# A change to a kernel

A Trainium2 kernel in Tile for eight cores. Each change is traced through the code before it is run; then its result is given, and at the end why.

## The reference

~~~python
import numpy as np
import jax
import jax.numpy as jnp
def _softmax(x, axis=-1):
    return jax.nn.softmax(x, axis=axis)
def _gelu(x):
    return jax.nn.gelu(x, approximate=True)
def _silu(x):
    return jax.nn.silu(x)
def _sigmoid(x):
    return jax.nn.sigmoid(x)
def _layernorm(x, axis=-1, eps=1e-05):
    m = jnp.mean(x, axis=axis, keepdims=True)
    v = jnp.var(x, axis=axis, keepdims=True)
    return (x - m) / jnp.sqrt(v + eps)
def _scatter_add(tgt, idx, src, axis=0):
    return tgt.at[idx].add(src)
def _segment_sum(src, seg, n):
    return jax.ops.segment_sum(src, seg, n)
kernel_name = 'mk_macaron_d1_jaxref_r4_12f82f'
def setup_float32(seed: int=0):
    np.random.seed(seed)
    _w = jnp.asarray
    def _L0_attn_setup():
        import jax, jax.numpy as jnp
        import numpy as np
        import math
        B, T, E, H = (4, 512, 256, 16)
        D = E // H
        rng = jax.random.key(0)
        k1, k2, k3, k4, k5 = jax.random.split(rng, 5)
        scale_w = 1.0 / math.sqrt(E)
        return {'query': jax.random.normal(k1, (B, T, E), jnp.float32), 'key': jax.random.normal(k2, (B, T, E), jnp.float32), 'value': jax.random.normal(k3, (B, T, E), jnp.float32), 'in_proj_weight': jax.random.normal(k4, (3 * E, E), jnp.float32) * scale_w, 'out_proj_weight': jax.random.normal(k5, (E, E), jnp.float32) * scale_w}
    _L0_attn_in = _L0_attn_setup()
    def _L0_ffn_setup():
        import jax, jax.numpy as jnp
        import numpy as np
        E = 8
        K = 2
        D = 256
        B, N = (4, 1024)
        DC = 128
        key = jax.random.key(0)
        ks = jax.random.split(key, 6)
        x = jax.random.normal(ks[0], (B, N, D), jnp.float32)
        cond = jax.random.normal(ks[1], (B, N, DC), jnp.float32)
        mask = jnp.ones((B, N), jnp.float32)
        W_shared = jax.random.normal(ks[2], (D, D), jnp.float32) * 0.02
        W_expert = jax.random.normal(ks[3], (D, D), jnp.float32) * 0.02
        W_gate = jax.random.normal(ks[4], (D, E - 1), jnp.float32) * 0.02
        bias = jnp.zeros((D,), jnp.float32)
        return dict(x=x, cond=cond, mask=mask, W_shared=W_shared, W_expert=W_expert, W_gate=W_gate, bias=bias)
    _L0_ffn_in = _L0_ffn_setup()
    _d = {'L0_attn_query': _L0_attn_in['query'], 'L0_attn_key': _L0_attn_in['key'], 'L0_attn_value': _L0_attn_in['value'], 'L0_attn_in_proj_weight': _L0_attn_in['in_proj_weight'], 'L0_attn_out_proj_weight': _L0_attn_in['out_proj_weight'], 'L0_ffn_cond': _L0_ffn_in['cond'], 'L0_ffn_mask': _L0_ffn_in['mask'], 'L0_ffn_W_shared': _L0_ffn_in['W_shared'], 'L0_ffn_W_expert': _L0_ffn_in['W_expert'], 'L0_ffn_W_gate': _L0_ffn_in['W_gate'], 'L0_ffn_bias': _L0_ffn_in['bias']}
    _x0 = _d['L0_attn_query']
    _d['L0_attn_query'] = jax.random.normal(jax.random.fold_in(jax.random.key(0), 1), (8, 1024, 256), dtype=_x0.dtype)
    del _x0
    return _d
def reference_float32(L0_attn_query, L0_attn_key, L0_attn_value, L0_attn_in_proj_weight, L0_attn_out_proj_weight, L0_ffn_cond, L0_ffn_mask, L0_ffn_W_shared, L0_ffn_W_expert, L0_ffn_W_gate, L0_ffn_bias):
    def _L0_attn_ref(query, key, value, in_proj_weight, out_proj_weight):
        import jax, jax.numpy as jnp
        import numpy as np
        import math
        B, T, E, H = (4, 512, 256, 16)
        D = E // H
        b, t, e = query.shape
        qkv = jnp.einsum('bte,fe->btf', query, in_proj_weight).reshape(b, t, 3, H, D)
        q = jnp.transpose(qkv[:, :, 0], (0, 2, 1, 3))
        k = jnp.transpose(qkv[:, :, 1], (0, 2, 1, 3))
        v = jnp.transpose(qkv[:, :, 2], (0, 2, 1, 3))
        q = q / math.sqrt(D)
        scores = jnp.einsum('bhqd,bhkd->bhqk', q, k)
        pos = jnp.arange(t)
        causal = pos[:, None] >= pos[None, :]
        scores = jnp.where(causal[None, None], scores, jnp.float32(-jnp.inf))
        attn = jax.nn.softmax(scores, axis=-1)
        out = jnp.einsum('bhqk,bhkd->bhqd', attn, v)
        out = jnp.transpose(out, (0, 2, 1, 3)).reshape(b, t, e)
        out = jnp.einsum('bte,fe->btf', out, out_proj_weight)
        return out
    def _L0_ffn_ref(x, cond, mask, W_shared, W_expert, W_gate, bias):
        import jax, jax.numpy as jnp
        import numpy as np
        E = 8
        K = 2
        D = 256
        B, N = (4, 1024)
        DC = 128
        b, n, d = x.shape
        T = b * n
        xf = x.reshape(T, d)
        scores = jax.nn.softmax(xf @ W_gate, axis=-1)
        expert_weights, _ = jax.lax.top_k(scores, K)
        expert_weights = expert_weights / expert_weights.sum(-1, keepdims=True)
        expert_indices = (jnp.arange(T * K) % E).reshape(T, K)
        te = expert_indices.reshape(-1)
        w = expert_weights.reshape(-1)
        capacity = K * T // E
        order = jnp.argsort(te, stable=True)
        sorted_e = te[order]
        hist = jnp.bincount(te, length=E)
        starts = jnp.concatenate([jnp.zeros((1,), hist.dtype), jnp.cumsum(hist)[:-1]])
        pos = jnp.arange(T * K) - starts[sorted_e]
        valid = pos < capacity
        dest = jnp.where(valid, sorted_e * capacity + pos, E * capacity)
        tok = order // K
        gathered = jnp.zeros((E * capacity + 1, d), x.dtype).at[dest].set(xf[tok])
        gathered = gathered[:-1]
        y = gathered @ W_expert.T
        contrib = w[order][:, None] * y[jnp.minimum(dest, E * capacity - 1)]
        moe_out = jnp.zeros((T, d), x.dtype).at[tok].add(jnp.where(valid[:, None], contrib, 0.0))
        shared = xf @ W_shared.T
        out = (shared + moe_out + bias).reshape(b, n, d)
        return out
    x = L0_attn_query
    x = x + 0.5 * _L0_ffn_ref(_layernorm(x, axis=-1), L0_ffn_cond, L0_ffn_mask, L0_ffn_W_shared, L0_ffn_W_expert, L0_ffn_W_gate, L0_ffn_bias)
    x = x + _L0_attn_ref(_layernorm(x, axis=-1), L0_attn_key, L0_attn_value, L0_attn_in_proj_weight, L0_attn_out_proj_weight)
    x = x + 0.5 * _L0_ffn_ref(_layernorm(x, axis=-1), L0_ffn_cond, L0_ffn_mask, L0_ffn_W_shared, L0_ffn_W_expert, L0_ffn_W_gate, L0_ffn_bias)
    return x
_drawn_inputs = setup_float32
def setup_float32(seed=0):
    import zlib
    import numpy as np
    out = dict(_drawn_inputs(seed))
    spreads = {'L0_ffn_bias': (0.0, 0.1)}
    factors = {}
    for name, (base, spread) in spreads.items():
        noise = np.random.default_rng([zlib.crc32(name.encode()), seed]).standard_normal(out[name].shape)
        drawn = base * np.exp(spread * noise) if base else spread * noise
        out[name] = jnp.asarray(drawn.astype(out[name].dtype))
    for name, factor in factors.items():
        out[name] = (out[name] * factor).astype(out[name].dtype)
    return out
def setup_inputs():
    return {k: jnp.asarray(v).astype(jnp.bfloat16) for k, v in setup_float32(0).items()}
def reference(**inputs):
    out = reference_float32(**{k: v.astype(jnp.float32) for k, v in inputs.items()})
    return jax.tree.map(lambda v: v.astype(jnp.bfloat16), out)
~~~

## The kernel

This version passes the check below.

~~~python
from concourse import mybir
import concourse.bass as bass
F32 = mybir.dt.float32
BF = mybir.dt.bfloat16
I32 = mybir.dt.int32
U16 = mybir.dt.uint16
ALU = mybir.AluOpType
ACTF = mybir.ActivationFunctionType
AX = mybir.AxisListType
PE = mybir.EngineType.PE
LIMIT = 64.0
SCALE = 0.25
EPS = 1e-5
NT = 8
H = 16
VW = 17
CHECK_AFTER = 3
EARLY = 10
O_BANK = 6
def input_shard_spec():
    return {"L0_attn_query": (("core_a", "core_b", "hbm"), None, None)}
def kernel(tc, ins, outs):
    nc = tc.nc
    x_in = ins["L0_attn_query"]
    out = outs[0]
    with (
        tc.sbuf_pool(name="const", bufs=1) as cp,
        tc.sbuf_pool(name="work", bufs=3) as wp,
        tc.sbuf_pool(name="probs", bufs=6) as pp,
        tc.psum_pool(name="psum", bufs=1) as psp,
    ):
        x_sb = cp.tile([128, NT, 256], BF, name="x_sb")
        xv = x_in[0].rearrange("(t p) e -> p t e", p=128)
        xT = cp.tile([128, 2, NT * 128], BF, name="xT")
        wsT = cp.tile([128, 2, 256], BF, name="wsT")
        weT = cp.tile([128, 2, 256], BF, name="weT")
        wiT = cp.tile([128, 2, 768], BF, name="wiT")
        woT = cp.tile([128, 2, 256], BF, name="woT")
        hb = cp.tile([128, 256], BF, name="hb")
        nc.scalar.dma_start(out=x_sb[:, 0:2, :], in_=xv[:, 0:2, :])
        nc.sync.dma_start_transpose(out=wsT[:], in_=ins["L0_ffn_W_shared"][:, :])
        nc.sync.dma_start_transpose(out=weT[:], in_=ins["L0_ffn_W_expert"][:, :])
        nc.scalar.dma_start(out=hb[:], in_=ins["L0_ffn_bias"].rearrange("(o e) -> o e", o=1).to_broadcast([128, 256]))
        nc.scalar.dma_start(out=x_sb[:, 2:8, :], in_=xv[:, 2:8, :])
        nc.sync.dma_start_transpose(out=wiT[:], in_=ins["L0_attn_in_proj_weight"][:, :])
        nc.sync.dma_start_transpose(out=xT[:, :, 256:1024], in_=x_in[0, 256:1024, :])
        nc.sync.dma_start_transpose(out=woT[:], in_=ins["L0_attn_out_proj_weight"][:, :])
        ident = cp.tile([128, 128], BF, name="ident")
        cofs = cp.tile([128, 128], BF, name="cofs")
        cdia = cp.tile([128, 128], BF, name="cdia")
        nhalf = cp.tile([128, NT], F32, name="nhalf")
        hmask = cp.tile([128, 8], F32, name="hmask")
        parm = cp.tile([128, 2], F32, name="parm")
        pmask = cp.tile([128, 2, 128], BF, name="pmask")
        ones = cp.tile([128, 128], F32, name="ones")
        hb2 = cp.tile([128, 256], BF, name="hb2")
        def constants():
            nc.vector.memset(ident[:], 1.0)
            nc.vector.memset(hmask[:], 1.0)
            nc.vector.memset(cofs[:], -1.0 / 256)
            nc.vector.memset(nhalf[:], -0.5)
            nc.gpsimd.affine_select(out=ident[:], in_=ident[:], pattern=[[-1, 128]], compare_op=ALU.is_equal,
                                    fill=0.0, base=0, channel_multiplier=1)
            nc.gpsimd.affine_select(out=hmask[:], in_=hmask[:], pattern=[[-16, 8]], compare_op=ALU.is_ge,
                                    fill=0.0, base=0, channel_multiplier=1)
            nc.gpsimd.affine_select(out=hmask[:], in_=hmask[:], pattern=[[16, 8]], compare_op=ALU.is_ge,
                                    fill=0.0, base=15, channel_multiplier=-1)
            nc.vector.tensor_tensor(out=cdia[:], in0=ident[:], in1=cofs[:], op=ALU.add)
            nc.vector.tensor_reduce(out=parm[:], in_=hmask[:].rearrange("p (g r) -> p r g", r=2), axis=AX.X, op=ALU.add)
            nc.vector.memset(pmask[:], 1.0)
            for r in range(2):
                nc.vector.tensor_scalar(out=pmask[:, r], in0=pmask[:, r], scalar1=parm[:, r:r + 1], scalar2=None, op0=ALU.mult)
            nc.vector.memset(v_sb[:, :, :, 16:17], 1.0)
        qkT = cp.tile([128, 4, NT * 128], BF, name="qkT")
        qm = cp.tile([128, 2, 2, NT * 128], BF, name="qm")
        v_sb = cp.tile([128, NT, H, VW], BF, name="v_sb")
        mabs = cp.tile([128, 4, 128], BF, name="mabs")
        wcT = cp.tile([128, 2, 256], BF, name="wcT")
        ps = psp.tile([128, 8, 512], F32, name="ps")
        o = ps[:, O_BANK, 0:H * VW].rearrange("p (h d) -> p h d", d=VW)
        banks = [4, 5, 7]
        turn = [0]
        def scratch(dims, dtype):
            turn[0] += 1
            ap = ps[:, banks[turn[0] % len(banks)], :]
            if dtype == BF:
                ap = ap.bitcast(BF)
            ap = ap[:, 0:dims[0] * (dims[1] if len(dims) > 1 else 1)]
            return ap.rearrange("p (a b) -> p a b", a=dims[0]) if len(dims) > 1 else ap
        def evac(out_ap, in_ap, eng):
            if eng == "s":
                nc.scalar.copy(out_ap, in_ap)
            else:
                nc.vector.tensor_copy(out_ap, in_ap)
        def stats(src, name, bufs=None, half=False):
            st = wp.tile([128, 6], F32, name="st" + name, bufs=bufs)
            mv = wp.tile([128, 2], F32, name="mv" + name, bufs=bufs)
            rs = wp.tile([128, 1], F32, name="rs" + name, bufs=bufs)
            nc.vector.bn_stats(out=st[:], in_=src)
            nc.vector.bn_aggr(out=mv[:], in_=st[:])
            nc.vector.tensor_scalar(out=rs[:], in0=mv[:, 1:2], scalar1=EPS, scalar2=4.0 if half else 1.0, op0=ALU.add, op1=ALU.mult)
            nc.gpsimd.tensor_tensor(out=rs[:], in0=rs[:], in1=nhalf[:, 0:1], op=ALU.pow)
            return mv, rs
        def transposed(src, name, eng):
            p = scratch((2, 128), BF)
            for ec in range(2):
                nc.tensor.transpose(p[:, ec, :], src[:, ec * 128:(ec + 1) * 128], ident[:])
            xt = wp.tile([128, 2, 128], BF, name="xt" + name)
            evac(xt[:], p, eng)
            return xt
        def residual(src, name, bufs=None):
            xb = wp.tile([128, 256], F32, name="xb" + name, bufs=bufs)
            nc.gpsimd.tensor_tensor(out=xb[:], in0=src, in1=hb2[:], op=ALU.add)
            return xb
        def ffn_mm(lhs, rs, xb, dst, name):
            p = scratch((256,), F32)
            for ec in range(2):
                nc.tensor.matmul(p, lhsT=lhs(ec), rhs=wcT[:, ec, :], start=(ec == 0), stop=(ec == 1))
            nc.vector.scalar_tensor_tensor(out=dst, in0=p, scalar=rs, in1=xb[:], op0=ALU.mult, op1=ALU.add)
        x1 = [cp.tile([128, 256], BF, name=f"x1_{t}") for t in range(NT)]
        on_all = cp.tile([128, NT, 256], BF, name="on_all")
        on = [on_all[:, t, :] for t in range(NT)]
        live = {}
        def centre(w, first):
            if first:
                live["pc"] = [scratch((256,), F32) for _ in range(2)]
            for ec in range(2):
                for k in range(2):
                    nc.tensor.matmul(live["pc"][ec], lhsT=(cdia if k == ec else cofs)[:], rhs=w[:, k, :],
                                     start=(first and k == 0), stop=(not first and k == 1), skip_group_check=True)
            if not first:
                nc.scalar.copy(wcT[:, 0], live["pc"][0])
                nc.vector.tensor_copy(wcT[:, 1], live["pc"][1])
        mva = cp.tile([128, NT, 2], F32, name="mva")
        rsa = cp.tile([128, NT, 1], F32, name="rsa")
        def a0(t):
            st = wp.tile([128, 6], F32, name="sta")
            nc.vector.bn_stats(out=st[:], in_=x_sb[:, t, :])
            nc.vector.bn_aggr(out=mva[:, t, :], in_=st[:])
        def a1(t0, t1):
            nc.vector.tensor_scalar(out=rsa[:, t0:t1], in0=mva[:, t0:t1, 1:2], scalar1=EPS, scalar2=4.0, op0=ALU.add, op1=ALU.mult)
            nc.gpsimd.tensor_tensor(out=rsa[:, t0:t1, 0], in0=rsa[:, t0:t1, 0], in1=nhalf[:, t0:t1], op=ALU.pow)
        def ax(t):
            live["a", t] = rsa[:, t, :], residual(x_sb[:, t, :], "a")
        def a2(t):
            rs, xb = live.pop(("a", t))
            xt = live.pop(("xT", t), None)
            ffn_mm(lambda ec: xt[:, ec, :] if xt is not None else xT[:, ec, t * 128:(t + 1) * 128], rs, xb, x1[t][:], "a")
            live["b", t] = stats(x1[t][:], "b")
        def a3(t):
            mv, rs = live.pop(("b", t))
            xn = wp.tile([128, 256], BF, name="xn")
            nc.vector.tensor_scalar(out=xn[:], in0=x1[t][:], scalar1=mv[:, 0:1], scalar2=rs[:], op0=ALU.subtract, op1=ALU.mult)
            live["n", t] = xn
        def b1(t):
            live["nT", t] = transposed(live.pop(("n", t)), "b", "s")
        def b2(t):
            xt = live["nT", t]
            sl = slice(t * 128, (t + 1) * 128)
            pq, pk = scratch((2, 128), F32), scratch((2, 128), F32)
            for qk, dst in enumerate((pq, pk)):
                for c in range(2):
                    for ec in range(2):
                        nc.tensor.matmul(dst[:, c, :], lhsT=wiT[:, ec, (2 * qk + c) * 128:(2 * qk + c + 1) * 128],
                                         rhs=xt[:, ec, :], start=(ec == 0), stop=(ec == 1), skip_group_check=True)
            if t == 0:
                for r in range(2):
                    nc.scalar.activation(out=qm[:, :, r, sl], in_=pq, func=ACTF.Copy, scale=parm[:, r:r + 1])
                nc.vector.tensor_copy(qkT[:, 2:4, sl], pk)
                nc.vector.tensor_copy(qkT[:, 0:2, sl], pq)
            else:
                nc.vector.tensor_copy(qkT[:, 0:2, sl], pq)
                for r in range(2):
                    nc.vector.tensor_scalar(out=qm[:, :, r, sl], in0=qkT[:, 0:2, sl], scalar1=parm[:, r:r + 1], scalar2=None, op0=ALU.mult)
                nc.scalar.copy(qkT[:, 2:4, sl], pk)
        def b3(t):
            xt = live.pop(("nT", t))
            pv = scratch((256,), F32)
            for ec in range(2):
                nc.tensor.matmul(pv, lhsT=xt[:, ec, :], rhs=wiT[:, ec, 512:768], start=(ec == 0), stop=(ec == 1))
            evac(v_sb[:, t, :, 0:16], pv.rearrange("p (h d) -> p h d", d=16), "s")
        def b4(t):
            sl = slice(t * 128, (t + 1) * 128)
            if t == 0:
                nc.vector.tensor_scalar(out=mabs[:].bitcast(U16), in0=qkT[:, :, sl].bitcast(U16), scalar1=0x7FFF, scalar2=None,
                                        op0=ALU.bitwise_and)
            else:
                ab = wp.tile([128, 4, 128], BF, name="ab")
                nc.vector.tensor_scalar(out=ab[:].bitcast(U16), in0=qkT[:, :, sl].bitcast(U16), scalar1=0x7FFF, scalar2=None,
                                        op0=ALU.bitwise_and)
                nc.vector.tensor_tensor(out=mabs[:], in0=mabs[:], in1=ab[:], op=ALU.max)
        safe = cp.tile([128, 1], I32, name="safe")
        def normalise(dst):
            rl = wp.tile([128, H, 1], F32, name="rl")
            nc.vector.reciprocal(rl[:], o[:, :, 16:17])
            nc.vector.tensor_tensor(out=dst.rearrange("p (h d) -> p h d", d=16), in0=o[:, :, 0:16],
                                    in1=rl[:].to_broadcast([128, H, 16]), op=ALU.mult)
        def key_tiles(i):
            if i <= 1:
                return list(range(i + 1))
            return list(range(i - 1)) + [i, i - 1]
        chunks = [(i, j, h) for i in range(NT) for j in key_tiles(i) for h in range(2)]
        probs = {}
        pairs = {}
        def scores(ns):
            for n in ns:
                pairs[n] = n % 2 if n < EARLY else (n - EARLY + 2) % 3
            for c in range(2):
                for n in ns:
                    i, j, h = chunks[n]
                    for g2 in range(2):
                        g = 2 * h + g2
                        rows = slice(32 * g, 32 * g + 32)
                        nc.tensor.matmul(ps[:, 2 * pairs[n] + g2, c * 256:(c + 1) * 256], lhsT=qkT[rows, 2 + c, j * 128:(j + 1) * 128],
                                         rhs=qm[rows, c, :, i * 128:(i + 1) * 128], start=True, stop=True,
                                         tile_position=(32 * g, 0), skip_group_check=True)
            for n in ns:
                i, j, h = chunks[n]
                pt = pp.tile([128, 8, 128], BF, name="pt")
                nc.scalar.activation(out=pt[:].rearrange("p (b e) q -> p b (e q)", b=2), in_=ps[:, 2 * pairs[n]:2 * pairs[n] + 2, :],
                                     func=ACTF.Exp, scale=SCALE)
                if j == i:
                    nc.gpsimd.affine_select(out=pt[:], in_=pt[:], pattern=[[0, 8], [1, 128]], compare_op=ALU.is_ge,
                                            fill=0.0, base=0, channel_multiplier=-1)
                probs[n] = pt
        left = {i: 2 * (i + 1) for i in range(NT)}
        def weigh(n):
            i, j, h = chunks[n]
            first = left[i] == 2 * (i + 1)
            left[i] -= 1
            pt = probs.pop(n)
            for e in range(8):
                g2, c, r = e // 4, e // 2 % 2, e % 2
                head = 8 * c + 2 * (2 * h + g2) + r
                nc.tensor.matmul(o[:, head, :], lhsT=pt[:, e, :], rhs=v_sb[:, j, head, :],
                                 start=(first and e == 0), stop=(left[i] == 0 and e == 7), skip_group_check=True)
            if left[i] == 0:
                if i <= CHECK_AFTER:
                    normalise(on[i])
                else:
                    onf = wp.tile([128, 256], BF, name="onf")
                    normalise(onf[:])
                    nc.vector.copy_predicated(on[i], safe[:].to_broadcast([128, 256]), onf[:])
                for fn in (c1, c2, d1, d2):
                    todo.append((fn, i))
        every = [cp.tile([128, 8, 256], BF, name=f"every{t}") for t in range(NT)]
        mine = [cp.tile([128, 256], BF, name=f"mine{t}") for t in range(NT)]
        def c1(i):
            live["oT", i] = transposed(on[i], "c", "v")
        def c2(i):
            xt = live.pop(("oT", i))
            p = scratch((256,), F32)
            for ec in range(2):
                nc.tensor.matmul(p, lhsT=xt[:, ec, :], rhs=woT[:, ec, :], start=(ec == 0), stop=(ec == 1))
            x2 = wp.tile([128, 256], BF, name="x2")
            nc.vector.tensor_tensor(out=x2[:], in0=p, in1=x1[i][:], op=ALU.add)
            live["x2", i] = x2
        def d1(i):
            x2 = live["x2", i]
            live["x2T", i] = transposed(x2, "d", "v")
            _, rs = stats(x2[:], "d", half=True)
            live["d", i] = rs[:], residual(x2[:], "d")
        def d2(i):
            xt = live.pop(("x2T", i))
            rs, xb = live.pop(("d", i))
            ffn_mm(lambda ec: xt[:, ec, :], rs, xb, mine[i][:], "d")
            sending.append(i)
        def bound_check():
            mx = wp.tile([128, 4], F32, name="mx")
            nc.vector.tensor_reduce(out=mx[:], in_=mabs[:], axis=AX.X, op=ALU.max)
            pr = wp.tile([128, 2, 1], F32, name="pr")
            nc.vector.tensor_tensor(out=pr[:, :, 0], in0=mx[:, 0:2], in1=mx[:, 2:4], op=ALU.mult)
            pg = wp.tile([128, 2, 8], F32, name="pg")
            nc.vector.tensor_tensor(out=pg[:], in0=pr[:].to_broadcast([128, 2, 8]),
                                    in1=hmask[:].rearrange("p (o g) -> p o g", o=1).to_broadcast([128, 2, 8]), op=ALU.mult)
            pb = scratch((16,), F32)
            nc.tensor.matmul(pb, lhsT=ones[:], rhs=pg[:].rearrange("p c g -> p (c g)"), start=True, stop=True)
            bnd = wp.tile([128, 1], F32, name="bnd")
            nc.vector.tensor_reduce(out=bnd[:], in_=pb, axis=AX.X, op=ALU.max)
            nc.vector.tensor_scalar(out=safe[:], in0=bnd[:], scalar1=LIMIT / SCALE, scalar2=None, op0=ALU.is_le)
        def exact_attention():
            cm = wp.tile([128, 1920], BF, name="cm", bufs=1)
            nc.gpsimd.memset(cm[:], 0.0)
            nc.gpsimd.affine_select(out=cm[:], in_=cm[:], pattern=[[-1, 1920]], compare_op=ALU.is_ge,
                                    fill=-3.0e38, base=896, channel_multiplier=1)
            with tc.For_i(0, NT) as i, tc.For_i(0, 2) as c, tc.For_i(0, 8) as s8:
                qs = wp.tile([128, 128], BF, name="qs", bufs=1)
                nc.vector.tensor_scalar(out=qs[:], in0=qkT[:, bass.ds(c, 1), bass.ds(i * 128, 128)].rearrange("p a b -> p (a b)"),
                                        scalar1=hmask[:, bass.ds(s8, 1)], scalar2=SCALE, op0=ALU.mult, op1=ALU.mult)
                kc = wp.tile([128, 1024], BF, name="kc", bufs=1)
                nc.vector.tensor_copy(kc[:], qkT[:, bass.ds(c + 2, 1), :].rearrange("p a b -> p (a b)"))
                vc = wp.tile([128, NT, VW], BF, name="vc", bufs=1)
                nc.vector.tensor_copy(vc[:], v_sb[:, :, bass.ds(c * 8 + s8, 1), :].rearrange("p t a d -> p t (a d)"))
                sm = wp.tile([128, 1024], F32, name="sm", bufs=1)
                for k0 in range(0, 1024, 512):
                    s = scratch((512,), F32)
                    nc.tensor.matmul(s, lhsT=qs[:], rhs=kc[:, k0:k0 + 512], start=True, stop=True)
                    nc.vector.tensor_tensor(out=sm[:, k0:k0 + 512], in0=s, in1=cm[:, bass.ds(i * -128 + (896 + k0), 512)], op=ALU.add)
                m1 = wp.tile([128, 1], F32, name="m1", bufs=1)
                nc.vector.tensor_reduce(out=m1[:], in_=sm[:], axis=AX.X, op=ALU.max)
                nc.vector.tensor_scalar(out=m1[:], in0=m1[:], scalar1=-1.0, scalar2=None, op0=ALU.mult)
                pe = wp.tile([128, 1024], BF, name="pe", bufs=1)
                nc.scalar.activation(out=pe[:], in_=sm[:], func=ACTF.Exp, bias=m1[:])
                pT = scratch((NT, 128), BF)
                for j in range(NT):
                    nc.tensor.transpose(pT[:, j, :], pe[:, j * 128:(j + 1) * 128], ident[:])
                pt = wp.tile([128, NT, 128], BF, name="pte", bufs=1)
                nc.vector.tensor_copy(pt[:], pT)
                for j in range(NT):
                    nc.tensor.matmul(o[:, 0, :], lhsT=pt[:, j, :], rhs=vc[:, j, :], start=(j == 0), stop=(j == NT - 1),
                                     skip_group_check=True)
                rl = wp.tile([128, 1], F32, name="rle", bufs=1)
                nc.vector.reciprocal(rl[:], o[:, 0, 16:17])
                nc.vector.tensor_scalar(out=on_all[:, bass.ds(i, 1), bass.ds(c * 128 + s8 * 16, 16)].rearrange("p a b -> p (a b)"),
                                        in0=o[:, 0, 0:16], scalar1=rl[:], scalar2=None, op0=ALU.mult)
        todo, sending = [], []
        start_of = {i: i * (i + 1) for i in range(NT)}
        weighed = [0]
        held = []
        def weigh_upto(n):
            while weighed[0] < n:
                weigh(weighed[0])
                weighed[0] += 1
        weighed = [EARLY - 2]
        def quad(m, steps=1):
            if m + 1 < len(chunks) // 2:
                scores([2 * m + 2, 2 * m + 3])
            if steps and len(todo) > 6:
                step()
            while weighed[0] < 2 * m:
                weigh(weighed[0])
                weighed[0] += 1
            for _ in range(steps):
                step()
        def step():
            if todo:
                fn, i = todo.pop(0)
                fn(i)
        ordered = {PE, mybir.EngineType.DVE, mybir.EngineType.Activation, mybir.EngineType.Pool}
        with tc.manual_schedule(engines=ordered):
            n = w = 0
            def score_early(t):
                nonlocal n
                if n < EARLY and chunks[n][0] <= t:
                    scores([n])
                    n += 1
            def weigh_early(lag):
                nonlocal w
                if w < n - lag and w < EARLY - 2:
                    weigh(w)
                    w += 1
            constants()
            a0(0)
            a1(0, 1)
            a0(1)
            centre(wsT, True)
            live["xT", 0] = transposed(x_sb[:, 0, :], "a", "s")
            a1(1, 2)
            nc.vector.tensor_scalar(out=hb2[:], in0=hb[:], scalar1=0.5, scalar2=None, op0=ALU.mult)
            ax(0)
            ax(1)
            centre(weT, False)
            live["xT", 1] = transposed(x_sb[:, 1, :], "a", "s")
            a0(2)
            a0(3)
            a2(0)
            a1(2, 4)
            a2(1)
            a3(0)
            ax(2)
            b1(0)
            a0(4)
            a0(5)
            b2(0)
            a3(1)
            score_early(0)
            score_early(0)
            b3(0)
            a2(2)
            a0(6)
            a0(7)
            a1(4, 8)
            b1(1)
            for t in range(1, NT):
                if t + 2 < NT:
                    ax(t + 2)
                b2(t)
                b3(t)
                if t + 1 < NT:
                    a3(t + 1)
                if t + 2 < NT:
                    a2(t + 2)
                score_early(t)
                if t < 4:
                    score_early(t)
                weigh_early(2)
                if t < 4:
                    weigh_early(2)
                if t + 1 < NT:
                    b1(t + 1)
            while n < EARLY:
                score_early(NT)
            gate = nc.gpsimd.memset(ones[:], 1.0)
            tc.hold_ready_signals([list(range(8))], gate.ins)
            banks[:] = [7]
            for i in range(CHECK_AFTER + 1, NT):
                nc.gpsimd.memset(on[i], 0.0)
            while w < EARLY - 2:
                weigh_early(0)
            split = start_of[CHECK_AFTER + 1] // 2
            bounds = list(range(NT))
            for m in range(EARLY // 2 - 1, split):
                quad(m, 0)
                for _ in range(2):
                    if bounds:
                        b4(bounds.pop(0))
                if not bounds:
                    bound_check()
                    bounds = None
            assert bounds is None
            while weighed[0] < 2 * split:
                weigh(weighed[0])
                weighed[0] += 1
        flag = nc.values_load(safe[0:1, 0:1], min_val=0, max_val=1)
        with tc.If(flag == 0, preferred_fallthrough_block=False):
            exact_attention()
        with tc.collective(replica_groups=[list(range(8))], shared_outs=[e[:] for e in every], sems=NT) as cc:
            pending = []
            def send():
                i = sending.pop(0)
                cc.remote_dma_broadcast_einops(every[i][:], mine[i][:], remote_sem=cc.sems[i], repeat="R p f -> S p R f")
                pending.append(i)
            def receive():
                i = pending.pop(0)
                cc.wait_inc(cc.sems[i], 16, acquire=[every[i][:]])
                nc.sync.dma_start(out=out[:, i * 128:(i + 1) * 128, :].rearrange("r p f -> p r f"), in_=every[i][:])
            with tc.manual_schedule(engines=ordered):
                for m in range(split, len(chunks) // 2):
                    if len(pending) > 1:
                        receive()
                    if sending:
                        send()
                    quad(m)
                while weighed[0] < len(chunks):
                    weigh(weighed[0])
                    weighed[0] += 1
                while todo:
                    step()
                while sending:
                    send()
                while pending:
                    receive()
~~~

## The check

Each version is built for the chip and then run in the instruction-level simulator with its race detector on. The run must end, and the outputs must be finite and agree with the reference within bounds. A version can fail by a data race, a semaphore race, a deadlock, NaN or inf, wrong values, a read of memory that it has not written, or a refusal by the build. The simulator fills memory that was never written with NaN and refuses most reads of bytes that still belong to an earlier tile. Tile gives a tile its slot at its first write; tiles of one tag take their slots in the order in which the code first writes them, while other ready work may be reordered; a deadlock over slots is found when the kernel is built.

## Change 1, to the kernel above

~~~diff
--- before.py
+++ after.py
@@ -15,7 +15,7 @@
 H = 16
 VW = 17
 CHECK_AFTER = 3
-EARLY = 10
+EARLY = 14
 O_BANK = 6
 def input_shard_spec():
     return {"L0_attn_query": (("core_a", "core_b", "hbm"), None, None)}
@@ -117,7 +117,8 @@
             for ec in range(2):
                 nc.tensor.matmul(p, lhsT=lhs(ec), rhs=wcT[:, ec, :], start=(ec == 0), stop=(ec == 1))
             nc.vector.scalar_tensor_tensor(out=dst, in0=p, scalar=rs, in1=xb[:], op0=ALU.mult, op1=ALU.add)
-        x1 = [cp.tile([128, 256], BF, name=f"x1_{t}") for t in range(NT)]
+        x1_all = cp.tile([128, NT, 256], BF, name="x1_all")
+        x1 = [x1_all[:, t, :] for t in range(NT)]
         on_all = cp.tile([128, NT, 256], BF, name="on_all")
         on = [on_all[:, t, :] for t in range(NT)]
         live = {}
@@ -145,12 +146,12 @@
         def a2(t):
             rs, xb = live.pop(("a", t))
             xt = live.pop(("xT", t), None)
-            ffn_mm(lambda ec: xt[:, ec, :] if xt is not None else xT[:, ec, t * 128:(t + 1) * 128], rs, xb, x1[t][:], "a")
-            live["b", t] = stats(x1[t][:], "b")
+            ffn_mm(lambda ec: xt[:, ec, :] if xt is not None else xT[:, ec, t * 128:(t + 1) * 128], rs, xb, x1[t], "a")
+            live["b", t] = stats(x1[t], "b")
         def a3(t):
             mv, rs = live.pop(("b", t))
             xn = wp.tile([128, 256], BF, name="xn")
-            nc.vector.tensor_scalar(out=xn[:], in0=x1[t][:], scalar1=mv[:, 0:1], scalar2=rs[:], op0=ALU.subtract, op1=ALU.mult)
+            nc.vector.tensor_scalar(out=xn[:], in0=x1[t], scalar1=mv[:, 0:1], scalar2=rs[:], op0=ALU.subtract, op1=ALU.mult)
             live["n", t] = xn
         def b1(t):
             live["nT", t] = transposed(live.pop(("n", t)), "b", "s")
@@ -235,31 +236,32 @@
                 nc.tensor.matmul(o[:, head, :], lhsT=pt[:, e, :], rhs=v_sb[:, j, head, :],
                                  start=(first and e == 0), stop=(left[i] == 0 and e == 7), skip_group_check=True)
             if left[i] == 0:
-                if i <= CHECK_AFTER:
-                    normalise(on[i])
-                else:
-                    onf = wp.tile([128, 256], BF, name="onf")
-                    normalise(onf[:])
-                    nc.vector.copy_predicated(on[i], safe[:].to_broadcast([128, 256]), onf[:])
+                normalise(on[i])
                 for fn in (c1, c2, d1, d2):
                     todo.append((fn, i))
         every = [cp.tile([128, 8, 256], BF, name=f"every{t}") for t in range(NT)]
         mine = [cp.tile([128, 256], BF, name=f"mine{t}") for t in range(NT)]
         def c1(i):
             live["oT", i] = transposed(on[i], "c", "v")
+            live["x1b", i] = residual(x1[i], "d")
         def c2(i):
             xt = live.pop(("oT", i))
             p = scratch((256,), F32)
             for ec in range(2):
                 nc.tensor.matmul(p, lhsT=xt[:, ec, :], rhs=woT[:, ec, :], start=(ec == 0), stop=(ec == 1))
             x2 = wp.tile([128, 256], BF, name="x2")
-            nc.vector.tensor_tensor(out=x2[:], in0=p, in1=x1[i][:], op=ALU.add)
-            live["x2", i] = x2
+            nc.vector.tensor_tensor(out=x2[:], in0=p, in1=x1[i], op=ALU.add)
+            xb = wp.tile([128, 256], F32, name="xb2")
+            if i < NT - 1:
+                nc.vector.tensor_tensor(out=xb[:], in0=p, in1=live.pop(("x1b", i))[:], op=ALU.add)
+            live["x2", i] = x2, xb, p
         def d1(i):
-            x2 = live["x2", i]
-            live["x2T", i] = transposed(x2, "d", "v")
+            x2, xb, p = live["x2", i]
+            live["x2T", i] = transposed(x2, "d", "v" if i < NT - 1 else "s")
             _, rs = stats(x2[:], "d", half=True)
-            live["d", i] = rs[:], residual(x2[:], "d")
+            if i == NT - 1:
+                nc.vector.tensor_tensor(out=xb[:], in0=p, in1=live.pop(("x1b", i))[:], op=ALU.add)
+            live["d", i] = rs[:], xb
         def d2(i):
             xt = live.pop(("x2T", i))
             rs, xb = live.pop(("d", i))
@@ -283,36 +285,54 @@
             nc.gpsimd.memset(cm[:], 0.0)
             nc.gpsimd.affine_select(out=cm[:], in_=cm[:], pattern=[[-1, 1920]], compare_op=ALU.is_ge,
                                     fill=-3.0e38, base=896, channel_multiplier=1)
-            with tc.For_i(0, NT) as i, tc.For_i(0, 2) as c, tc.For_i(0, 8) as s8:
-                qs = wp.tile([128, 128], BF, name="qs", bufs=1)
-                nc.vector.tensor_scalar(out=qs[:], in0=qkT[:, bass.ds(c, 1), bass.ds(i * 128, 128)].rearrange("p a b -> p (a b)"),
-                                        scalar1=hmask[:, bass.ds(s8, 1)], scalar2=SCALE, op0=ALU.mult, op1=ALU.mult)
-                kc = wp.tile([128, 1024], BF, name="kc", bufs=1)
-                nc.vector.tensor_copy(kc[:], qkT[:, bass.ds(c + 2, 1), :].rearrange("p a b -> p (a b)"))
-                vc = wp.tile([128, NT, VW], BF, name="vc", bufs=1)
-                nc.vector.tensor_copy(vc[:], v_sb[:, :, bass.ds(c * 8 + s8, 1), :].rearrange("p t a d -> p t (a d)"))
-                sm = wp.tile([128, 1024], F32, name="sm", bufs=1)
-                for k0 in range(0, 1024, 512):
-                    s = scratch((512,), F32)
-                    nc.tensor.matmul(s, lhsT=qs[:], rhs=kc[:, k0:k0 + 512], start=True, stop=True)
-                    nc.vector.tensor_tensor(out=sm[:, k0:k0 + 512], in0=s, in1=cm[:, bass.ds(i * -128 + (896 + k0), 512)], op=ALU.add)
-                m1 = wp.tile([128, 1], F32, name="m1", bufs=1)
-                nc.vector.tensor_reduce(out=m1[:], in_=sm[:], axis=AX.X, op=ALU.max)
-                nc.vector.tensor_scalar(out=m1[:], in0=m1[:], scalar1=-1.0, scalar2=None, op0=ALU.mult)
-                pe = wp.tile([128, 1024], BF, name="pe", bufs=1)
-                nc.scalar.activation(out=pe[:], in_=sm[:], func=ACTF.Exp, bias=m1[:])
-                pT = scratch((NT, 128), BF)
-                for j in range(NT):
-                    nc.tensor.transpose(pT[:, j, :], pe[:, j * 128:(j + 1) * 128], ident[:])
-                pt = wp.tile([128, NT, 128], BF, name="pte", bufs=1)
-                nc.vector.tensor_copy(pt[:], pT)
-                for j in range(NT):
-                    nc.tensor.matmul(o[:, 0, :], lhsT=pt[:, j, :], rhs=vc[:, j, :], start=(j == 0), stop=(j == NT - 1),
-                                     skip_group_check=True)
-                rl = wp.tile([128, 1], F32, name="rle", bufs=1)
-                nc.vector.reciprocal(rl[:], o[:, 0, 16:17])
-                nc.vector.tensor_scalar(out=on_all[:, bass.ds(i, 1), bass.ds(c * 128 + s8 * 16, 16)].rearrange("p a b -> p (a b)"),
-                                        in0=o[:, 0, 0:16], scalar1=rl[:], scalar2=None, op0=ALU.mult)
+            with tc.For_i(0, NT) as i:
+                with tc.For_i(0, 2) as c, tc.For_i(0, 8) as s8:
+                    qs = wp.tile([128, 128], BF, name="qs", bufs=1)
+                    nc.vector.tensor_scalar(out=qs[:], in0=qkT[:, bass.ds(c, 1), bass.ds(i * 128, 128)].rearrange("p a b -> p (a b)"),
+                                            scalar1=hmask[:, bass.ds(s8, 1)], scalar2=SCALE, op0=ALU.mult, op1=ALU.mult)
+                    kc = wp.tile([128, 1024], BF, name="kc", bufs=1)
+                    nc.vector.tensor_copy(kc[:], qkT[:, bass.ds(c + 2, 1), :].rearrange("p a b -> p (a b)"))
+                    vc = wp.tile([128, NT, VW], BF, name="vc", bufs=1)
+                    nc.vector.tensor_copy(vc[:], v_sb[:, :, bass.ds(c * 8 + s8, 1), :].rearrange("p t a d -> p t (a d)"))
+                    sm = wp.tile([128, 1024], F32, name="sm", bufs=1)
+                    for k0 in range(0, 1024, 512):
+                        s = scratch((512,), F32)
+                        nc.tensor.matmul(s, lhsT=qs[:], rhs=kc[:, k0:k0 + 512], start=True, stop=True)
+                        nc.vector.tensor_tensor(out=sm[:, k0:k0 + 512], in0=s, in1=cm[:, bass.ds(i * -128 + (896 + k0), 512)], op=ALU.add)
+                    m1 = wp.tile([128, 1], F32, name="m1", bufs=1)
+                    nc.vector.tensor_reduce(out=m1[:], in_=sm[:], axis=AX.X, op=ALU.max)
+                    nc.vector.tensor_scalar(out=m1[:], in0=m1[:], scalar1=-1.0, scalar2=None, op0=ALU.mult)
+                    pe = wp.tile([128, 1024], BF, name="pe", bufs=1)
+                    nc.scalar.activation(out=pe[:], in_=sm[:], func=ACTF.Exp, bias=m1[:])
+                    pT = scratch((NT, 128), BF)
+                    for j in range(NT):
+                        nc.tensor.transpose(pT[:, j, :], pe[:, j * 128:(j + 1) * 128], ident[:])
+                    pt = wp.tile([128, NT, 128], BF, name="pte", bufs=1)
+                    nc.vector.tensor_copy(pt[:], pT)
+                    for j in range(NT):
+                        nc.tensor.matmul(o[:, 0, :], lhsT=pt[:, j, :], rhs=vc[:, j, :], start=(j == 0), stop=(j == NT - 1),
+                                         skip_group_check=True)
+                    rl = wp.tile([128, 1], F32, name="rle", bufs=1)
+                    nc.vector.reciprocal(rl[:], o[:, 0, 16:17])
+                    nc.vector.tensor_scalar(out=on_all[:, bass.ds(i, 1), bass.ds(c * 128 + s8 * 16, 16)].rearrange("p a b -> p (a b)"),
+                                            in0=o[:, 0, 0:16], scalar1=rl[:], scalar2=None, op0=ALU.mult)
+                oc = wp.tile([128, 256], BF, name="oc", bufs=1)
+                nc.vector.tensor_copy(oc[:], on_all[:, bass.ds(i, 1), :].rearrange("p a b -> p (a b)"))
+                p = scratch((2, 128), BF)
+                for ec in range(2):
+                    nc.tensor.transpose(p[:, ec, :], oc[:, ec * 128:(ec + 1) * 128], ident[:])
+                ot = wp.tile([128, 2, 128], BF, name="ot", bufs=1)
+                nc.vector.tensor_copy(ot[:], p)
+                y = scratch((256,), F32)
+                for ec in range(2):
+                    nc.tensor.matmul(y, lhsT=ot[:, ec, :], rhs=woT[:, ec, :], start=(ec == 0), stop=(ec == 1))
+                x1i = x1_all[:, bass.ds(i, 1), :].rearrange("p a b -> p (a b)")
+                nc.vector.tensor_tensor(out=x1i, in0=y, in1=x1i, op=ALU.add)
+            nc.gpsimd.memset(on_all[:], 0.0)
+            nc.gpsimd.memset(v_sb[:, :, :, 0:16], 0.0)
+            nc.gpsimd.memset(qm[:], 0.0)
+            for pt in probs.values():
+                nc.gpsimd.memset(pt[:], 1.0)
         todo, sending = [], []
         start_of = {i: i * (i + 1) for i in range(NT)}
         weighed = [0]
@@ -362,11 +382,11 @@
             centre(weT, False)
             live["xT", 1] = transposed(x_sb[:, 1, :], "a", "s")
             a0(2)
-            a0(3)
             a2(0)
-            a1(2, 4)
             a2(1)
             a3(0)
+            a0(3)
+            a1(2, 4)
             ax(2)
             b1(0)
             a0(4)
@@ -375,49 +395,44 @@
             a3(1)
             score_early(0)
             score_early(0)
+            b1(1)
             b3(0)
             a2(2)
             a0(6)
             a0(7)
             a1(4, 8)
-            b1(1)
             for t in range(1, NT):
                 if t + 2 < NT:
                     ax(t + 2)
-                b2(t)
-                b3(t)
                 if t + 1 < NT:
                     a3(t + 1)
+                b2(t)
+                if t + 1 < NT:
+                    b1(t + 1)
+                score_early(t)
+                b3(t)
                 if t + 2 < NT:
                     a2(t + 2)
+                weigh_early(2)
                 score_early(t)
-                if t < 4:
-                    score_early(t)
                 weigh_early(2)
-                if t < 4:
-                    weigh_early(2)
-                if t + 1 < NT:
-                    b1(t + 1)
             while n < EARLY:
                 score_early(NT)
             gate = nc.gpsimd.memset(ones[:], 1.0)
             tc.hold_ready_signals([list(range(8))], gate.ins)
             banks[:] = [7]
-            for i in range(CHECK_AFTER + 1, NT):
-                nc.gpsimd.memset(on[i], 0.0)
             while w < EARLY - 2:
                 weigh_early(0)
             split = start_of[CHECK_AFTER + 1] // 2
             bounds = list(range(NT))
             for m in range(EARLY // 2 - 1, split):
                 quad(m, 0)
-                for _ in range(2):
+                for _ in range(3):
                     if bounds:
                         b4(bounds.pop(0))
-                if not bounds:
+                if m == split - 2:
                     bound_check()
-                    bounds = None
-            assert bounds is None
+            assert not bounds
             while weighed[0] < 2 * split:
                 weigh(weighed[0])
                 weighed[0] += 1
~~~

### Trace

1. The diff, hunk by hunk.
 - `EARLY` goes from 10 to 14, which alters `pairs`, the split between early and late scoring, and the start of `weighed`.
 - `x1` becomes slices of one tile, `x1_all`. `a2` and `a3` drop the `[:]`.
 - `weigh` always calls `normalise(on[i])`. The tag `onf` and `copy_predicated` go.
 - `c1` adds `residual(x1[i], "d")` (tag `xbd`, Pool). `c2` adds tag `xb2` and stores `p`, a PSUM scratch view, in `live`. `d1` evacuates with "s" for tile 7 and reads `p` there.
 - `exact_attention` projects, adds into `x1_all`, then clears `on_all`, `v_sb`, `qm` and sets the `probs` tiles.
 - Early calls are reordered; the memsets of `on[4..7]` go; three `b4` calls run per trip; `bound_check` runs at `split - 2`.

2. `EARLY = 14`. Tiles give 2, 4, 6, 8, ... chunks, so starts are 0, 2, 6, 12, 20. Before the loop n = 2. At t=1 chunk 2 is scored, chunk 0 weighed, chunk 3 scored, chunk 1 weighed. At t=4 chunks 8 and 9 are scored and 6 and 7 weighed. At t=6 chunks 12 and 13 are scored and 10 and 11 weighed, so n = 14 and w = 12. At t=7 nothing remains. Chunk 8 has i=2, j=2, and `v_sb[2]` comes from `b3(2)`, earlier in the code. Chunks 4 and 5 need `v_sb[1]`, written at t=1. Every weighed tile has its values.

3. Do scores hit scratch banks? For n < 14, `n % 2` gives banks 0 to 3, while scratch rotates over 4, 5, 7 and `o` is bank 6. Chunk 14 gets `(14-14+2)%3 = 2`, banks 4 and 5, but it is issued in `quad(6)`, after `banks[:] = [7]`. Chunk 15 gets pair 0, chunk 16 pair 1. No scratch use of banks 4 or 5 follows.

4. Slots of `pt`, six of them. `weighed = [12]`. `quad(6)` scores 14 and 15, so 12 to 15 are live. `quad(7)` scores 16 and 17 before weighing 12 and 13, so six are live. `quad(8)` first scores 18 and 19 after 12 and 13 were weighed, again six. Six fit.

5. Bounds: `split = 20 // 2 = 10`. The trips are m = 6, 7, 8, 9. Tiles 0-2, 3-5, then 6-7 go through `b4`; at m = 8 `bound_check()` runs after them. `assert not bounds` holds and `safe` is written before `values_load`.

6. Reordered front part. `a2(0)` and `a2(1)` need `rsa` for 0 and 1, from `a1(0,1)` and `a1(1,2)`, both earlier. `a1(2,4)` follows `a0(3)`, and `a2(2)` comes later. `b1(1)` follows `a3(1)`. In the loop `a3(t+1)` reads what `a2(t+1)` left one trip before (for t=1, `a2(2)` before the loop), and `b1(t+1)` follows it. `xtb` has at most two live of three slots; `xn`, `mvb` and `xba` stay within three. Scratch: `b2(0)` uses banks 7 and 4, `b1(1)` bank 5, `b3(0)` bank 7, each evacuated before its bank is given out again in code order.

7. Removed memsets of `on[4..7]`. Who reads them before a write? `c1(i)` reads `on[i]` after `normalise(on[i])` has written all 16 heads of 16 columns. `exact_attention` reads row i of `on_all` into `oc` only after c in 0..1 and s8 in 0..7 wrote all 256 columns. No unwritten read is met.

8. The exact branch. It adds the projected exact attention to `x1_all`, then zeros `on_all`, so tiles 0 to 3 still in `todo` project zero. Later tiles score zero from `qm`, and `exp(0) = 1` with the ones column of `v_sb` kept; live `probs` become 1. The denominator is positive and the numerator zero. Pool touches SBUF only there. The branch is consistent.

9. The new adds in `c2`. `xb = p + (x1 + hb2)` equals `x2 + hb2` without the bf16 rounding, one PSUM input on VectorE, which the Trainium skill's PSUM page allows (at most one tensor input from PSUM). `x1b` is fp32 SBUF, written by Pool in `c1`. For i < 7 both reads of `p` are in `c2`, before the next scratch call. `xbd` is one deep, `xb2` at most one or two deep, out of three.

10. Tile 7: is `p` still intact when `d1(7)` reads it? `c2(7)` does `p = scratch((256,), F32)`. Since `banks[:] = [7]` is never undone in the printed code, `turn[0] % 1 = 0` gives bank 7, fp32 columns 0 to 255, bytes 0 to 1023. `d1(7)` then calls `transposed(x2, "d", ... "s")` first, and its `scratch((2, 128), BF)` is bank 7 again, bitcast, 256 bf16 elements, bytes 0 to 511. Those are fp32 columns 0 to 127 of `p`. Both transposes write there. Only afterwards comes `nc.vector.tensor_tensor(out=xb[:], in0=p, in1=live.pop(("x1b", i))[:], op=ALU.add)`.

11. Following it. `ps` is one tile, so the read is ordered after the transposes and refused by nothing: it is initialised, in bounds and of the same tile. The PSUM page says a transpose overwrites, in 2-byte element pairs per word. So columns 0 to 127 of `p` now hold pairs of bf16 values of x2 transposed, read as fp32: finite numbers of about the size of the upper element, order 1. Columns 128 to 255 keep the true product. `xb` for tile 7 is thus `x1 + hb2` plus an unrelated value of order 1 instead of the attention output in half its columns. `d2(7)` feeds it to `mine[7]`, which is broadcast to every core's `every[7]` and to `out`. That is 128 of 1024 rows, half the columns, one sixteenth of the output.

12. Could another order save it? The engines are in a manual schedule in code order, and the data dependency through the same bytes puts the add after the transposes. No schedule gives the old `p`.

13. Space: `x1_all` replaces equal bytes; `xb2` adds 3 KiB, `oc` and `ot` 1 KiB, while `onf` gave back 1.5 KiB. Small growth.

14. Weighing. The slots, the bank plan of early scores, the bound check and the exact branch close. The one fault is the read of `p` in `d1(7)` after bank 7 was overwritten by the transpose of x2. It is certain on every schedule, ordered, finite and raises no refusal. The forecast is wrong values in the last query tile.

Verdict before the run: it gives wrong values (chance of passing: 4 in 100).

### Result

The version gave wrong values.

~~~text
AssertionError: relative error 2.338181e-01 > 2e-2
assert 0.2338181367267008 < 0.02
~~~

## Trying a fix

Steps 10 and 11 found this fault: `d1(7)` reads `p` after `transposed` overwrote bank 7. That accounts for the message's relative error 0.2338 against the bound 2e-2. The repair can give the transpose another bank; 4 and 5 are free once the last scores are issued.

~~~diff
--- before.py
+++ after.py
@@ -460,4 +460,5 @@
                     weigh(weighed[0])
                     weighed[0] += 1
+                banks[:] = [4, 5, 7]
                 while todo:
                     step()
~~~

After chunk 71 is weighed no score is left, so scratch may rotate over banks 4, 5 and 7 again. `c2(7)`, `d1(7)` and `d2(7)` make three consecutive calls and get three different banks, so `p` outlives the transpose and the late add. Space is unchanged. The risk is a dependency on the last exponentials in banks 4 and 5, but `ps` is one tracked tile. A second value error hidden by the first is the remaining doubt. Chance of passing: 93 in 100.

The patched version passed the check.

The pass confirms the cause, and the patch cures it: tile 7's transpose no longer shares a bank with `p`, and no overlap is given up. No other printed read has this slip. The cause's "free once the last scores are issued" is too early: chunk 71 has pair 2, so its `Exp` still reads banks 4 and 5, and that read has to end first. The patched version was not run on a chip.

## Why change 1 failed

A `scratch` view lasts only until its bank comes round again, and with `banks[:] = [7]` that is the very next call. In the kernel before the change `c2` consumed `p` at once and `d1` built its residual from `x2` in SBUF, so one bank was enough.

A chip would be harmed too (not run): the code fixes the order, and the PSUM page of the Trainium skill says such a transpose overwrites.

The trace in hindsight. The forecast was right, and by the real cause. Steps 10 and 11 decided it, and both hold. The share of one sixteenth recounts correctly; if the measure is a root-sum-square, which the message does not state, and the error in those elements is about as large as the output, it gives about 0.25, near the reported error. Recounting confirms the 12 chunks weighed early, the six live `pt` slots, the `b4` groups 0-2, 3-5, 6-7, and scratch banks 7, 4, 5, 7 in step 6. The patched version passes with the bank list alone changed, so steps 2 to 7 hide no second fault that this check can see. Step 8, the exact branch, is not settled by the message or by the pass.

To carry over. When a change moves the last read of a PSUM scratch view later, in the same function or another, count the scratch calls between its making and that read against the number of banks then in rotation. Dependency tracking on one shared tile orders such a reuse but does not refuse it.
